# A change to a kernel

A Trainium2 kernel in raw Bass. Each change is traced through the code before it is run; then its result is given, and at the end why.

## The inputs

From the reference program:

~~~python
kernel_name = 'mk_sandwich_d2_jaxref_r8_ec12b3'
~~~

The reference program's inputs, by name, type and shape:

~~~text
L0_attn_x: float32 [4, 512, 256]
L0_attn_rms_w: float32 [256]
L0_attn_wq: float32 [256, 256]
L0_attn_bq: float32 [256]
L0_attn_wk: float32 [256, 256]
L0_attn_bk: float32 [256]
L0_attn_wv: float32 [256, 256]
L0_attn_bv: float32 [256]
L0_attn_wo: float32 [256, 256]
L0_attn_bo: float32 [256]
L0_ffn_Wg: float32 [256, 8]
L0_ffn_w1: float32 [8, 256, 1024]
L0_ffn_w2: float32 [8, 1024, 256]
L1_attn_W_qkv: float32 [768, 256]
L1_attn_W_proj: float32 [256, 256]
L1_ffn_gate_w: float32 [8, 256]
L1_ffn_w_gate: float32 [8, 128, 256]
L1_ffn_w_up: float32 [8, 128, 256]
L1_ffn_w_down: float32 [8, 256, 128]
L1_ffn_sh_gate: float32 [256, 256]
L1_ffn_sh_up: float32 [256, 256]
L1_ffn_sh_down: float32 [256, 256]
L1_ffn_se_gate_w: float32 [1, 256]
~~~

## The kernel

This version passes the check below. Parts that the changes do not touch are left out, as marked.

~~~python
from contextlib import ExitStack
import numpy as np
import concourse.bass as bass
from concourse import mybir
F32 = mybir.dt.float32
BF16 = mybir.dt.bfloat16
F32R = mybir.dt.float32r
I32 = mybir.dt.int32
U32 = mybir.dt.uint32
ALU = mybir.AluOpType
ACT = mybir.ActivationFunctionType
AX_X = mybir.AxisListType.X
P = 128
BATCH, SEQ, D = 4, 512, 256
HEADS, HD = 16, 16
KC = D // P
TPB = SEQ // P
TILES = BATCH * TPB
PADT = 0
XT = TILES
GROUPS = 4
HPG = HEADS // GROUPS
# ... lines 23 to 25 left out
VW = 32
CLEAR = TPB
E0, FF, CAP = 8, 1024, 640
FC = FF // P
CT = CAP // P
# ... lines 31 to 36 left out
class Joining:
    def __init__(self, nc, ctx, keep, tag, then_stats=True):
        self.nc, self.keep, self.then_stats = nc, keep, then_stats
        sb = lambda n, shape: ctx.enter_context(nc.sbuf_tensor(f"{tag}_{n}", shape, F32))
        sem = lambda n: ctx.enter_context(nc.semaphore(f"{tag}_{n}"))
# ... lines 42 to 64 left out
    def normalise_tile(self, dve, k, n0, i):
        sub = self.keep["sub"]
# ... lines 67 to 73 left out
    def add(self, dve, k, n0):
        x, sub = self.keep["x"], self.keep["sub"]
# ... lines 76 to 95 left out
    def sub_root(self, pool, gate, k):
        held(pool, gate, self.var_ready, k * self.VARS + 1)
        self.nc.gpsimd.tensor_tensor(self.inv[:, :], self.var_eps[:, 0, :],
                                     self.minus_half[:, :].to_broadcast([P, TPB]), ALU.pow)\
            .then_inc(self.root_ready, 1)
    def x_root(self, pool, gate, k, n0):
        held(pool, gate, self.var_ready, k * 2 + 2)
        self.nc.gpsimd.tensor_tensor(self.keep["rstd"][:, bass.ds(n0, TPB)], self.var_eps[:, 1, :],
                                     self.minus_half[:, :].to_broadcast([P, TPB]), ALU.pow)\
            .then_inc(self.root_ready, 1)
PASSES = ((0, 0), (0, 1), (1, 0))
MAXES, PROBS = 11, 10
# ... lines 108 to 116 stand in the diff
def max_work(k):
    if k < 4:
        return [(k, 3, 0)]
# ... lines 120 to 123 left out
    return [(h, 0, h * P) for h in range(HPG)]
# ... lines 125 to 136 left out
def misc_plan(rope, q_tiles):
# ... lines 138 to 140 left out
    def early(name, T):
# ... lines 142 to 151 left out
        T = (b - 1) * GROUPS
# ... lines 153 to 166 left out
        T = (b + 1) * GROUPS
# ... lines 168 to 172 left out
    first = [("yt", 0, 0), ("yt", 0, 1)] + [("pr", 0, j) for j in project_order(rope)]
    values = [("v", 0, 0), ("v", 0, 1)]
    first = first + values if rope else first[:4] + values + first[4:]
# ... lines 176 to 189 left out
    order = first + sorted(start, key=lambda name: start[name]) + final
    fills_at, done_at = {}, {}
    for name in sorted(start, key=lambda name: start[name]):
        T, at = start[name]
        if name[0] in HALVED:
            fills_at.setdefault((T, at), []).append((name, 0))
            fills_at.setdefault((T, at + 1) if at + 1 < MAXES else (T + 1, 0), []).append((name, 1))
        else:
# ... lines 198 to 204 stand in the diff
    DIMS = HD // 2 if rope else HD
    SLOT = 32 if rope else 64
    Q_TILES = HPG * SLOT // P
    PER_TILE = HPG // Q_TILES
    ROWS = slice(2, 2 + 3 * DIMS)
    TILE_HEADS = P // DIMS
    PT = 2 * HEADS // TILE_HEADS
    x, sub, mean, rstd, rin = keep["x"], keep["sub"], keep["mean"], keep["rstd"], keep["rin"]
# ... lines 213 to 217 left out
    with ExitStack() as ctx:
        def sb(name, shape, dt=F32):
            return ctx.enter_context(nc.sbuf_tensor(f"a{layer}_{name}", shape, dt))
        def psum(name, shape, dt=F32):
            return ctx.enter_context(nc.psum_tensor(f"a{layer}_{name}", shape, dt))
        def sem(name):
            held_sems.append(nc.alloc_semaphore(name=f"a{layer}_{name}"))
            return held_sems[-1]
        if not rope:
            w_qk = sb("w_qk", [P, KC, 4, P])
            w_v, w_o = sb("w_v", [P, KC, D]), sb("w_o", [P, KC, D])
        identr = sb("identr", [P, P], F32R)
        if rope:
            w_qk, w_v, w_o, w_g, rms_w = early["qk"], early["v"], early["o"], early["g"], early["rms_w"]
            bias, bias_v, bias_o, rot = early["bias"], early["bias_v"], early["bias_o"], (early["rot1"], early["rot2"])
            part = [sb("part_q", [P, 2, SEQ]), sb("part_k", [P, 2, SEQ])]
# ... lines 234 to 246 stand in the diff
        o_t = sb("o_t", [P, KC, SEQ])
        stats, moments = sb("stats", [P, TPB, 6]), sb("moments", [P, 2, TPB, 2])
        var_eps, inv = sb("var_eps", [P, 2, TPB]), sb("inv", [P, TPB])
# ... lines 250 to 253 left out
        weights_in, cleared_rows, ones_in = sem("weights_in"), sem("cleared_rows"), sem("ones_in")
        mask_wide = sem("mask_wide")
        v_zeroed, v_ready, identr_ready = sem("v_zeroed"), sem("v_ready"), sem("identr_ready")
        y_first, y_ready = sem("y_first"), sem("y_ready")
        m_full, m_free = [[sem(f"{n}{i}") for i in range(M_BANKS)] for n in ("m_full", "m_free")]
        rotated, turned, hi_done, pieces = sem("rotated"), sem("turned"), sem("hi_done"), sem("pieces")
        pieces_out = [sem(f"pieces_out{i}") for i in range(2)]
        stacked = [sem(f"stacked{i}") for i in range(STACKS)]
# ... lines 262 to 269 left out
        q_zeroed = sem("q_zeroed")
# ... lines 271 to 281 left out
            before, ones = sb("before", [P, P], BF16), sb("ones", [P, P], BF16)
# ... lines 283 to 314 left out
        block = ctx.enter_context(nc.Block())
        @block.sync
        def _(sp):
# ... lines 318 to 320 left out
            def store_pieces(b, at):
                j = ORDER[at]
                sp.wait_ge(pieces, b * PT + (at + 1))
                rows = slice(0, 2) if j < PT // 2 else slice(0, 3, 2)
                rest = 2 if j < PT // 2 else 1
                sp.dma_start(scratch[b % 2, j, rows].rearrange("r p s -> p r s"),
                             hi[at % 2][:, :].bitcast(F32).unsqueeze(1).to_broadcast([P, 2, SEQ]))\
                  .then_inc(pieces_out[at % 2], 16)
                sp.dma_start(scratch[b % 2, j, rest], lo[at % 2][:, :].bitcast(F32)).then_inc(pieces_out[at % 2], 16)
            def load_stacks(t):
                b, g = divmod(t, GROUPS)
                if g % SHARED == 0:
                    for i in range(2):
# ... lines 334 to 340 stand in the diff
                    tile_no, at = divmod(g * HPG + h, TILE_HEADS)
                    base = h % PER_TILE * SLOT
                    rows = slice(base + ROWS.start, base + ROWS.stop)
                    for j, dst in ((tile_no, q_st[t % STACKS][rows, h // PER_TILE, :]),
                                   (PT // 2 + tile_no, k_st[t % STACKS][rows, h, :])):
                        src = scratch[b % 2, j].rearrange("r (d h) s -> r d h s", h=TILE_HEADS)
                        sp.dma_start(dst.bitcast(F32), src[:, :, at, :].rearrange("r d s -> (r d) s"))\
                          .then_inc(stacked[t % STACKS], 16)
            def clear_slots(first, last):
                for m in range(first, last):
# ... lines 351 to 362 left out
            for T in range(STEPS):
                b, g = divmod(T, GROUPS)
                if wide and g == 0:
                    if b > 0:
                        sp.wait_ge(wide_lo, b * len(wide))
# ... lines 368 to 373 left out
                if rope and T == 11:
                    sp.dma_start(w1["raw"][:, :, :], w["w1"][0].rearrange("(c p) f -> p c f", p=P)).then_inc(first_in, 16)
                if rope and T == 12:
                    sp.dma_start(w2["raw"][:, :, :], w["w2"][0].rearrange("(c p) d -> p c d", p=P)).then_inc(second_in, 16)
# ... lines 378 to 380 left out
                            store_pieces(b + 1, at)
            if rope:
# ... lines 383 to 390 stand in the diff
                    pool.wait_ge(n_chain, 5)
                elif i == 0:
                    pool.wait_ge(c_root[1], b + 1)
                if b == BATCH - 1 and i == 0 and rope:
                    pool.wait_ge(keep["cleared"], 16 * (E0 + 1) * -(-CT // CLEAR))
                nc.gpsimd.tensor_scalar(tile(sub, n), tile(x, n), mean[:, n:n + 1],
                                        (rin if rope else rstd)[:, n:n + 1], ALU.subtract, ALU.mult).then_inc(y_ready, 1)
            def causal(t, n):
# ... lines 399 to 401 left out
                nc.gpsimd.affine_select(out=blocks, in_=blocks, compare_op=ALU.is_ge, fill=0.0, base=0,
                                        pattern=[[0, HPG], [1, P]], channel_multiplier=-1).then_inc(masked, 1)
            def turn(b, which):
                pool.wait_ge(rotated, b * 4 + 2 * which + 2)
                nc.gpsimd.tensor_tensor(part[which][:, 0, :], part[which][:, 0, :], part[which][:, 1, :],
                                        ALU.add).then_inc(turned, 1)
            def lower(b, which):
                pool.wait_ge(hi_done, b * 2 + which + 1)
                nc.gpsimd.tensor_tensor(lo[which][:, :], part[which][:, 0, :], hi[which][:, :].bitcast(F32),
                                        ALU.subtract).then_inc(pieces, 1)
            def residual(b, i):
# ... lines 413 to 415 left out
                nc.gpsimd.tensor_scalar(resid[:, i, :], tile(x, n), mean[:, n:n + 1], rstd[:, n:n + 1],
                                        ALU.subtract, ALU.mult).then_inc(centred, 1)
# ... lines 418 to 432 left out
            def first_root(which):
                pool.wait_ge(n_var_ready, which + 1)
                nc.gpsimd.tensor_tensor((rstd, rin)[which][:, TPB:TILES], n_var[:, TPB:TILES],
                                        minus_half[:, :].to_broadcast([P, TILES - TPB]), ALU.pow).then_inc(n_root, 1)
# ... lines 437 to 445 left out
            def scatter(n):
# ... lines 447 to 449 left out
                for k in range(2):
                    nc.gpsimd.indirect_dma_start(
                        out=w["dispatched"][:, :], out_offset=bass.IndirectOffsetOnAxis(ap=put_at[:, k, n:n + 1], axis=0),
                        in_=sub[:, n, :], in_offset=None, bounds_check=SLOTS - 1, oob_is_err=False).then_inc(scattered, 16)
# ... lines 454 to 461 left out
            def combine_root(which, b):
                pool.wait_ge(c_var_ready[which], b + 1)
                out = (c_inv[:, :], rstd[:, b * TPB:(b + 1) * TPB])[which]
# ... lines 465 to 483 stand in the diff
                combine_root(0, 0)
                gather(TPB + 1)
# ... lines 486 to 522 left out
                        nc.gpsimd.tensor_tensor(w1["lo"][:, :, :], w1["raw"][:, :, :], w1["hi"][:, :, :].bitcast(F32),
                                                ALU.subtract).then_inc(first_lo, 1)
# ... lines 525 to 547 left out
            if rope:
# ... lines 549 to 552 left out
                pool.wait_ge(scattered, 16 * 2 * TILES)
        @block.scalar
        def _(act):
            def y_evac(b, c):
                name = ("yt", b, c)
                filled(act, name)
                if rope:
                    nc.scalar.mul(y_t[:, c, :], bank(name)[:, :], rms_w[:, c:c + 1]).then_inc(free(name), 1)
                else:
                    nc.scalar.copy(y_t[:, c, :], bank(name)[:, :]).then_inc(free(name), 1)
            def buffer_free(b, j):
                need(act, pieces_out[j % 2], 32 * (b * PT // 2 + j // 2))
            def upper(b, which):
                act.wait_ge(turned, b * 2 + which + 1)
                buffer_free(b, which)
                nc.scalar.copy(hi[which][:, :], part[which][:, 0, :]).then_inc(hi_done, 1)
            def upper_evac(b, j):
                name, at = ("pr", b, j), ORDER.index(j)
                filled(act, name)
                buffer_free(b, at)
                nc.scalar.copy(hi[at % 2][:, :], bank(name)[:, :]).then_inc(hi_done, 1)
# ... lines 574 to 580 stand in the diff
            def less_evac(t, n):
                name = ("nm", t, n)
                filled(act, name)
                nc.scalar.copy(q_less[:, n, :], bank(name)[:, :]).then_inc(free(name), 1)
            def o_evac(b, c):
                name = ("ot", b, c)
                filled(act, name)
                if rope:
                    nc.scalar.activation(o_t[:, c, :], bank(name)[:, :], ACT.Identity,
                                         bias=bias_v[:, c:c + 1]).then_inc(free(name), 1)
                else:
                    nc.scalar.copy(o_t[:, c, :], bank(name)[:, :]).then_inc(free(name), 1)
# ... lines 593 to 598 left out
            def route_evac(b, c):
# ... lines 600 to 603 left out
                nc.scalar.copy(ry_t[:, c, :], bank(name)[:, :]).then_inc(free(name), 1)
# ... lines 605 to 622 left out
            def level(which, like):
                shape = list(like.shape)
# ... lines 625 to 628 left out
            def clear_stack(i):
                nc.scalar.copy(k_st[i][:, :, :], level(0, k_st[i][:, :, :])).then_inc(cleared_rows, 1)
                nc.scalar.copy(q_st[i][:, :, :], level(0, q_st[i][:, :, :])).then_inc(q_zeroed, 1)
                act.wait_ge(cleared_rows, i + 1)
                for h in range(HPG):
                    base = h % PER_TILE * SLOT
                    rows = k_st[i][base:base + SLOT, h, :]
                    nc.scalar.copy(rows, keep["level"][base:base + SLOT, 1:2].to_broadcast([SLOT, SEQ])).then_inc(ones_in, 1)
            if not rope:
                clear_stack(0)
                nc.scalar.copy(nm[:, :, :, :], level(0, nm[:, :, :, :])).then_inc(v_zeroed, 1)
                for b in range(2):
                    for i in range(TPB):
                        nc.scalar.copy(v[:, b, i, :, HD:VW], level(0, v[:, b, i, :, HD:VW])).then_inc(v_zeroed, 1)
                act.wait_ge(v_zeroed, 2 * TPB + 1)
                for b in range(2):
                    last = nc.scalar.copy(v[:, b, :, :, HD:HD + 1].rearrange("p i h c -> p i (h c)"),
                                          level(1, v[:, b, :, :, HD:HD + 1].rearrange("p i h c -> p i (h c)")))
                last.then_inc(v_ready, 1)
                for i in range(1, STACKS):
                    clear_stack(i)
            if rope:
                act.wait_ge(keep["early_in"]["rms_w"], 16)
# ... lines 652 to 659 stand in the diff
                for j in ORDER[0:2]:
                    upper_evac(0, j)
            for i in range(2):
                v_evac(0, i)
# ... lines 664 to 669 stand in the diff
                    for name in DONE_AT.get((T, s), ()):
                        if name[0] == "nm":
                            less_evac(T - 1, name[2])
# ... lines 673 to 682 left out
                    if s == 6 and 0 <= T - 2 < STEPS:
# ... lines 684 to 686 left out
                        nc.scalar.copy(pv_sb[:, :], ps_pv[:, :]).then_inc(pv_copied, 1)
                    if rope and (T, s) in ((13, 6), (16, 9)):
                        route_exp((T - 13) // 3)
                    if rope and T == 13 and s == 6:
                        act.wait_ge(first_in, 16)
                        nc.scalar.copy(w1["hi"][:, :, :], w1["raw"][:, :, :]).then_inc(first_hi, 1)
# ... lines 693 to 712 left out
        def _(pe):
# ... lines 714 to 831 left out
            for i in range(TPB):
                pe.wait_ge(y_first, i + 1)
# ... lines 834 to 838 left out
            for name in FIRST[KC:]:
                if rope and name in (("pr", 0, 0), ("v", 0, 0)):
                    pe.wait_ge(keep["early_in"]["qk" if name[0] == "pr" else "v"], 16)
                fill_whole(name)
            if rope:
                for n in ("o", "g"):
                    pe.wait_ge(keep["early_in"][n], 16)
            pe.wait_ge(identr_ready, 1)
            for T in range(STEPS + 2):
# ... lines 848 to 854 stand in the diff
                    if prob_at(T, s):
                        prob_unit(*prob_at(T, s))
                    for name, half in FILLS_AT.get((T, s), ()):
# ... lines 858 to 872 left out
        @block.vector
        def _(dve):
            def first_rows():
                for i in range(TPB):
                    nc.vector.tensor_scalar(tile(sub, i), tile(x, i), mean[:, i:i + 1], (rin if rope else rstd)[:, i:i + 1],
                                            ALU.subtract, ALU.mult).then_inc(y_first, 1)
            def small_constants():
                nc.vector.tensor_copy(identr[:, :], ident[:, :]).then_inc(identr_ready, 1)
# ... lines 881 to 898 stand in the diff
                if j % 2 == 0:
                    need(dve, pieces, (b - 1) * 2 + j // 2 + 1)
                nc.vector.scalar_tensor_tensor(part[j // 2][:, j % 2, :], bank(name)[:, :], bias[:, j:j + 1],
# ... lines 902 to 907 stand in the diff
                nc.vector.tensor_tensor(lo[at % 2][:, :], bank(name)[:, :], hi[at % 2][:, :].bitcast(F32),
                                        ALU.subtract).then_inc(free(name), 1)
                dve.wait_ge(free(name), FILL[name][1] + 1)
                dve.sem_inc(pieces, 1)
            def project_evac(b, j):
                if rope:
                    rotate(b, j)
                else:
                    lower_evac(b, j)
            def unit_max(t, k):
# ... lines 918 to 920 left out
                if k < 8:
# ... lines 922 to 925 left out
                    nc.vector.tensor_tensor_reduce(masked_s[n % 2][:, 0:wd], ps[:, 0:wd], mask_f[:, SEQ - wd:SEQ], -1.0,
                                                   -NEG, ALU.add, ALU.min, nmax[:, t % 2, i, h:h + 1]).then_inc(a_free, 1)
# ... lines 928 to 1043 left out
            def place(b):
# ... lines 1045 to 1058 left out
                after(nc.vector.tensor_tensor(far[:, :, at], far[:, :, at], slot[:, :, at], ALU.add))
                after(nc.vector.tensor_copy(put_at[:, :, at], far[:, :, at]))
                dve.sem_inc(slots_ready, 1)
            def weigh(b):
                at = slice(b * TPB, (b + 1) * TPB)
                dve.wait_ge(exp_done, b + 1)
                after(nc.vector.tensor_reduce(total[:, at], expd[:, at, 0:E0], AX_X, ALU.add))
                after(nc.vector.reciprocal(inv_total[:, at], total[:, at]))
                nc.vector.tensor_tensor(gates[:, 0, at], expd[:, at, E0], inv_total[:, at], ALU.mult)
                after(nc.vector.tensor_tensor(gates[:, 1, at], expd[:, at, E0 + 1], inv_total[:, at], ALU.mult))
# ... lines 1069 to 1075 stand in the diff
                    last = nc.vector.bn_stats(n_stats[:, n, :], tile(x, n))
                last.then_inc(n_chain, 1)
                dve.wait_ge(n_chain, 1)
                for n in range(TPB, TILES):
                    last = nc.vector.bn_aggr(n_moments[:, n, :], n_stats[:, n, :])
                last.then_inc(n_chain, 1)
                dve.wait_ge(n_chain, 2)
# ... lines 1083 to 1094 stand in the diff
                n = b * TPB + i
                dve.wait_ge(gathered[n % DEEP], 32 * (n // DEEP + 1))
                nc.vector.tensor_scalar(rows2[n % DEEP][:, 0, :], rows2[n % DEEP][:, 0, :], gates[:, 0, n:n + 1], None,
                                        ALU.mult).then_inc(scaled_done, 1)
                dve.wait_ge(scaled_done, n + 1)
                nc.vector.scalar_tensor_tensor(tile(sub, n), rows2[n % DEEP][:, 1, :], gates[:, 1, n:n + 1],
                                               rows2[n % DEEP][:, 0, :], ALU.mult, ALU.add).then_inc(summed, 1)
                dve.wait_ge(summed, n + 1)
                nc.vector.bn_stats(c_stats[:, i, :], tile(sub, n)).then_inc(c_stats_done[0], 1)
            def combine_variance(which, b):
# ... lines 1105 to 1111 left out
                nc.vector.tensor_scalar(c_var[:, which, :], c_moments[:, which, :, 1], EPS, None,
                                        ALU.add).then_inc(c_var_ready[which], 1)
            def combine_normalise(b, i):
# ... lines 1115 to 1117 left out
                nc.vector.tensor_scalar(tile(sub, n), tile(sub, n), c_moments[:, 0, i, 0:1], c_inv[:, i:i + 1],
                                        ALU.subtract, ALU.mult).then_inc(c_normed, 1)
            def combine_add(b):
                n0 = b * TPB
                dve.wait_ge(c_normed, n0 + TPB)
                nc.vector.tensor_tensor(x[:, n0:n0 + TPB, :], x[:, n0:n0 + TPB, :], sub[:, n0:n0 + TPB, :],
                                        ALU.add).then_inc(c_joined, 1)
# ... lines 1125 to 1128 left out
            def evac(name):
                kind, b, n = name
                if kind == "pr":
                    project_evac(b, n)
                elif kind == "out" and rope:
                    out_evac(b, n)
                elif kind == "otr":
                    o_norm(b)
                elif kind == "lg":
                    choose_top(b)
                elif kind == "rk":
# ... lines 1140 to 1153 stand in the diff
                    combine_sum(0, i)
                combine_variance(0, 0)
                for i in range(TPB):
# ... lines 1157 to 1178 left out
                dve.wait_ge(v_ready, 1)
# ... lines 1180 to 1265 left out
            else:
                dve.wait_ge(x_root, 1)
                for i in range(TPB):
                    nc.vector.tensor_scalar(tile(sub, i), tile(x, i), mean[:, i:i + 1], rstd[:, i:i + 1], ALU.subtract,
                                            ALU.mult).then_inc(y_first, 1)
# ... lines 1271 to 1280 stand in the diff
            def load_rows(b):
                sp.dma_start(x[:, PADT + b * TPB:PADT + (b + 1) * TPB, :],
                             x_in[b].rearrange("(n p) d -> p n d", p=P)).then_inc(keep["x_loaded"][b], 16)
            load_rows(0)
            for n in EARLY:
# ... lines 1286 to 1302 stand in the diff
            for m in (ident, identb):
                nc.gpsimd.affine_select(out=m[:, :], in_=m[:, :], compare_op=ALU.not_equal, fill=1.0, base=0,
                                        pattern=[[-1, P]], channel_multiplier=1).then_inc(built, 1)
            nc.gpsimd.affine_select(out=keep["mask_q"][:, :], in_=keep["mask_q"][:, :], compare_op=ALU.is_ge, fill=NEG,
                                    base=0, pattern=[[-1, P]], channel_multiplier=1).then_inc(built, 1)
def norm_phase(nc, keep):
    x, mean, rstd, rin = keep["x"], keep["mean"], keep["rstd"], keep["rin"]
    lo, hi = 0, TPB
    with ExitStack() as ctx:
        def sb(n, shape, dt=F32):
            return ctx.enter_context(nc.sbuf_tensor(f"norm_{n}", shape, dt))
        def sem(n):
            return ctx.enter_context(nc.semaphore(f"norm_{n}"))
# ... lines 1316 to 1320 left out
        block = ctx.enter_context(nc.Block())
        @block.gpsimd
        def _(pool):
            for r, out in enumerate((rstd, rin)):
                pool.wait_ge(var_ready, r + 1)
                nc.gpsimd.tensor_tensor(out[:, lo:hi], var_eps[:, :], minus_half[:, :].to_broadcast([P, TPB]),
                                        ALU.pow).then_inc(root_ready, 1)
        @block.vector
        def _(dve):
            done = [0]
            def after(ins):
                done[0] += 1
                ins.then_inc(chain, 1)
                dve.wait_ge(chain, done[0])
            for n in range(TPB):
                if n % TPB == 0:
                    dve.wait_ge(keep["x_loaded"][n // TPB], 16)
                last = nc.vector.bn_stats(stats[:, n, :], x[:, lo + n, :])
            after(last)
            for n in range(TPB):
                last = nc.vector.bn_aggr(moments[:, n, :], stats[:, n, :])
            after(last)
            nc.vector.tensor_scalar(var_eps[:, :], moments[:, :, 1], EPS, None, ALU.add).then_inc(var_ready, 1)
            after(nc.vector.tensor_copy(mean[:, lo:hi], moments[:, :, 0]))
            dve.wait_ge(root_ready, 1)
            after(nc.vector.tensor_tensor(mean_sq[:, :], moments[:, :, 1], rstd[:, lo:hi], ALU.mult))
            after(nc.vector.tensor_tensor(mean_sq[:, :], mean_sq[:, :], rstd[:, lo:hi], ALU.mult))
            nc.vector.tensor_scalar(var_eps[:, :], mean_sq[:, :], EPS, None, ALU.add).then_inc(var_ready, 1)
            dve.wait_ge(root_ready, 2)
            after(nc.vector.tensor_tensor(rin[:, lo:hi], rin[:, lo:hi], rstd[:, lo:hi], ALU.mult))
def keep_all(nc, ctx):
    def sb(name, shape, dt=F32):
        return ctx.enter_context(nc.sbuf_tensor(f"kept_{name}", shape, dt))
    return {"x": sb("x", [P, XT, D]), "sub": sb("sub", [P, XT, D]), "mean": sb("mean", [P, XT]),
# ... lines 1355 to 1357 left out
            "gate": ctx.enter_context(nc.semaphore("gate"))}
# ... lines 1359 to 1369 left out
def expert_phase(nc, keep, w, w1, w2):
    ident = keep["ident"]
    PAIR = 2
# ... lines 1373 to 1376 left out
    with ExitStack() as ctx:
        def sb(n, shape, dt=F32):
            return ctx.enter_context(nc.sbuf_tensor(f"exp_{n}", shape, dt))
        def sem(n):
            return ctx.enter_context(nc.semaphore(f"exp_{n}"))
        def banks(n, count):
            return [ctx.enter_context(nc.psum_tensor(f"exp_ps_{n}{i}", [P, SEQ], F32)) for i in range(count)]
        rows = [sb(f"rows{i}", [P, CT, D]) for i in range(PAIR)]
        x_t = [sb(f"x_t_{n}", [P, KC * CAP], F32R) for n in ("hi", "lo")]
        h = [sb(f"h_{n}", [P, FC, CAP], F32R) for n in ("hi", "lo")]
# ... lines 1387 to 1412 left out
        block = ctx.enter_context(nc.Block())
        @block.sync
        def _(sp):
            for p in range(PAIR):
                sp.sem_inc(stored[p], 16)
            sp.sem_inc(w2_in, 16)
            load_rows(sp, 0, 0)
            sp.wait_ge(rows_in[0], 16)
            load_rows(sp, 1, 1)
            load_weights(sp, "w1", w1, w1_in, 1)
            sp.wait_ge(t_full, T_FILLS)
            load_rows(sp, 2, 0)
            with sp.Fori(0, E0 // PAIR - 1) as it:
                for p in range(PAIR):
                    e = it * PAIR + p
                    held(sp, gate, w2_ready, e + 1)
                    load_weights(sp, "w2", w2, w2_in, e + 1)
                    held(sp, gate, t_full, fills(it, p, T_FILLS, 2 * T_FILLS))
                    load_rows(sp, e + 3, 1 - p)
                    held(sp, gate, w1_ready, e + 2)
                    load_weights(sp, "w1", w1, w1_in, e + 2)
                    store(sp, it, p)
            sp.wait_ge(w2_ready, E0 - 1)
            load_weights(sp, "w2", w2, w2_in, E0 - 1)
            sp.wait_ge(w1_ready, E0)
            sp.sem_inc(w1_in, 16)
            store(sp, E0 // PAIR - 1, 0)
            for n in range(O_FILLS):
                cols = slice(n * SEQ, min((n + 1) * SEQ, CT * D))
                sp.wait_ge(o_free, E0 * O_FILLS - O_FILLS + n + 1 + O_BANKS)
                sp.dma_start(results[(E0 - 1) * CAP:E0 * CAP, :].rearrange("(p t) d -> p (t d)", t=CT)[:, cols],
                             out[PAIR - 1][:, cols]).then_inc(stored[PAIR - 1], 16)
            sp.wait_ge(stored[0], 16 * (E0 // PAIR + 1))
            sp.wait_ge(stored[PAIR - 1], 16 * (E0 // PAIR + O_FILLS))
        @block.gpsimd
        def _(pool):
            pool.sem_inc(w1_ready, 1)
            def lower(of, hi_ready, count, ready):
                held(pool, gate, hi_ready, count)
                nc.gpsimd.tensor_tensor(of["lo"][:, :, :], of["raw"][:, :, :], of["hi"][:, :, :].bitcast(F32),
                                        ALU.subtract).then_inc(ready, 1)
            with pool.Fori(0, E0 // PAIR) as it:
                for p in range(PAIR):
                    lower(w2, w2_hi_ready, it * PAIR + (p + 1), w2_ready)
                    lower(w1, w1_hi_ready, it * PAIR + (p + 1), w1_ready)
        @block.scalar
        def _(act):
            def t_upper(it, p, n):
                src, dst = t_block(n)
                act.wait_ge(t_full, fills(it, p, T_FILLS, n + 1))
                nc.scalar.copy(x_t[0][:, dst], ps_t[(p * T_FILLS + n) % T_BANKS][:, src]).then_inc(t_hi, 1)
            def upper(of, loaded, count, ready):
                act.wait_ge(loaded, count)
                nc.scalar.copy(of["hi"][:, :, :], of["raw"][:, :, :]).then_inc(ready, 1)
            for n in range(T_FILLS):
                t_upper(0, 0, n)
            with act.Fori(0, E0 // PAIR) as it:
                for p in range(PAIR):
                    for n in range(U_FILLS):
                        f, half = divmod(n, 2)
                        act.wait_ge(u_full, fills(it, p, U_FILLS, n + 1))
                        nc.scalar.activation(h[0][:, f, half * HALF:(half + 1) * HALF],
                                             ps_u[n % U_BANKS][:, 0:HALF], ACT.Relu).then_inc(u_hi, 1)
                        if n == W2_AT:
                            upper(w2, w2_in, it * 32 + 16 * (p + 1), w2_hi_ready)
                    t_upper(it, p + 1, 0)
                    upper(w1, w1_in, it * 32 + 16 * (p + 1), w1_hi_ready)
                    for n in range(1, T_FILLS):
                        t_upper(it, p + 1, n)
        @block.vector
        def _(dve):
# ... lines 1484 to 1516 left out
        def _(pe):
# ... lines 1518 to 1567 left out
def dense_phase(nc, keep, w, wide, out):
    x, sub, mean, rstd, ident = keep["x"], keep["sub"], keep["mean"], keep["rstd"], keep["ident"]
# ... lines 1570 to 1575 left out
    with ExitStack() as ctx:
        def sb(n, shape, dt=F32):
            return ctx.enter_context(nc.sbuf_tensor(f"dense_{n}", shape, dt))
        def psum(n, shape, dt=F32):
            return ctx.enter_context(nc.psum_tensor(f"dense_{n}", shape, dt))
        def sem(n):
            return ctx.enter_context(nc.semaphore(f"dense_{n}"))
        def pair(n, shape):
            return [sb(f"{n}_{part}", shape, F32R) for part in ("hi", "lo")]
# ... lines 1585 to 1590 left out
        diff, two = sb("diff", [P, 2, TPB]), sb("two", [P, 2, TPB])
# ... lines 1592 to 1611 left out
        block = ctx.enter_context(nc.Block())
        @block.sync
        def _(sp):
            sp.dma_start(w_r_raw[:, :, :], w["r"]).then_inc(w_in, 16)
            sp.dma_start(w_down_raw[:, :, :], w["down"]).then_inc(down_in, 16)
            for b in range(BATCH):
                sp.wait_ge(join.joined, b + 1)
                sp.dma_start(out[b].rearrange("(n p) d -> p n d", p=P),
                             x[:, b * TPB:(b + 1) * TPB, :]).then_inc(stored, 16)
            sp.wait_ge(stored, 16 * BATCH)
        @block.gpsimd
        def _(pool):
            nc.gpsimd.iota(numbers[:, :], [[1, E1]], base=0, channel_multiplier=0,
                           allow_small_or_imprecise_dtypes=True).then_inc(consts, 1)
            nc.gpsimd.memset(mix_parts[:, :, :].bitcast(F32), 0.0).then_inc(parts_clear, 1)
            nc.gpsimd.tensor_tensor(select[:, :, :], ident[:, 0:NE].unsqueeze(2).to_broadcast([P, NE, P]),
                                    ident[:, LO_AT:LO_AT + NE].unsqueeze(2).to_broadcast([P, NE, P]),
                                    ALU.add).then_inc(selects, 1)
            for m in range(BLOCKS + 1):
                b, n = divmod(m, HB)
                if m < HB:
                    pool.wait_ge(down_hi, n + 1)
                    nc.gpsimd.tensor_tensor(w_down[1][:, n, :], w_down_raw[:, n, :], w_down[0][:, n, :].bitcast(F32),
                                            ALU.subtract).then_inc(down_lo, 1)
                if m > 0:
                    pool.wait_ge(h_hi, m)
                    nc.gpsimd.tensor_tensor(h[1][:, (m - 1) % H_BUFS, :], mixed[(m - 1) % 2][:, :],
                                            h[0][:, (m - 1) % H_BUFS, :].bitcast(F32), ALU.subtract).then_inc(h_lo, 1)
                if n in (0, 1) and b + 1 < BATCH:
                    for i in range(2 * n, 2 * n + 2):
                        at = (b + 1) * TPB + i
                        nc.gpsimd.tensor_scalar(sub[:, at, :], x[:, at, :], mean[:, at:at + 1], rstd[:, at:at + 1],
                                                ALU.subtract, ALU.mult).then_inc(y_ready, 1)
                if m == 4:
                    late.sub_root(pool, gate, 0)
                if m == 9:
                    late.x_root(pool, gate, 0, late_row)
                if n == 5 and 0 < b < BATCH:
                    join.sub_root(pool, gate, b - 1)
            join.sub_root(pool, gate, BATCH - 1)
        @block.scalar
        def _(act):
# ... lines 1654 to 1701 left out
        def _(pe):
# ... lines 1703 to 1791 left out
        def _(dve):
# ... lines 1793 to 1844 left out
            for m in range(BLOCKS + 1):
# ... lines 1846 to 1883 left out
                if 0 < b < BATCH:
# ... lines 1885 to 1889 left out
                    if n == 6:
                        for i in range(TPB):
                            join.normalise_tile(dve, b - 1, (b - 1) * TPB, i)
                        join.add(dve, b - 1, (b - 1) * TPB)
            dve.wait_ge(out_done, BATCH * 2)
            join.all_on_vector(dve, BATCH - 1, (BATCH - 1) * TPB)
def program(nc, io, out):
    with ExitStack() as ctx:
        keep = keep_all(nc, ctx)
        scratch = [nc.dram_tensor(f"scratch{i}", (2, n, 3, P, SEQ), F32, kind="Internal").ap() for i, n in enumerate((2, 4))]
        dispatched = nc.dram_tensor("dispatched", ((E0 + 1) * CAP, D), F32, kind="Internal").ap()
# ... lines 1901 to 1907 stand in the diff
        with ExitStack() as moe:
            w1 = {part: moe.enter_context(nc.sbuf_tensor(f"w1_{part}", [P, KC, FF], F32 if part == "raw" else F32R))
                  for part in ("raw", "hi", "lo")}
            w2 = {"raw": moe.enter_context(nc.sbuf_tensor("w2_raw", [P, FC, D], F32))}
            experts = {n[3:]: a for n, a in io.items() if n.startswith("m0_")} | {"dispatched": dispatched,
# ... lines 1913 to 1922 stand in the diff
                                  for part in ("hi", "lo"))) for n in ("gate", "up")]
        attention_phase(nc, keep, {n[3:]: a for n, a in io.items() if n.startswith("a1_")}
                        | {"scratch": scratch[1], "results": results}, 1, route, wide=wide)
        dense_phase(nc, keep, {n[3:]: a for n, a in io.items() if n.startswith("m1_")}, wide, out)
def laid_out(inputs):
    a = {n: np.asarray(v) for n, v in inputs.items()}
    even, odd, every = list(range(0, HD, 2)), list(range(1, HD, 2)), list(range(HEADS))
    g = {n[len("L0_attn_"):]: v for n, v in a.items() if n.startswith("L0_attn_")}
# ... lines 1931 to 1950 left out
def kernel(**inputs):
# ... lines 1952 to 1955 left out
    io = {n[3:]: nc.dram_tensor(n, v.shape, mybir.dt.from_np(v.dtype), kind="ExternalInput").ap()
# ... lines 1957 to 1960 left out
~~~

## The check

Each version is built for the chip and then run in the instruction-level simulator with its race detector on. The run must end, and the outputs must be finite and agree with the reference within bounds. A version can fail by a data race, a semaphore race, a deadlock, NaN or inf, wrong values, a read of memory that it has not written, or a refusal by the build. The simulator fills memory that was never written with NaN and refuses most reads of bytes that still belong to an earlier tile. The race detector takes semaphore waits and drains, with what follows from them, as order. Queue order serves between TensorE's matmuls and transposes, except in the row-tile case below; on another engine it does not order a compute instruction's write after an earlier compute instruction's read, whatever the distance. It also counts as data races, when nothing orders them, two engines on one PSUM bank and 32-partition quadrant, reads included; two matmuls from different row tiles of one tiling mode into one bank and quadrant; and two Pool instructions in which different Q7 cores both read or both write the same 16 partitions, the cores being counted from each operand's start partition. A wait on an engine's compute instruction covers its earlier compute instructions. Most reads of SBUF or PSUM bytes last written under another tensor's name are refused, padding included.

## Change 1, to the kernel above

~~~diff
--- before.py
+++ after.py
@@ -108,9 +108,14 @@
 LAG = 3
 A_BANKS, B_BANKS, M_BANKS = 3, 2, 2
 STACKS = 3
-EARLY = {"qk": [P, KC, 4, P], "rms_w": [P, KC], "bias": [P, 4], "rot1": [P, SEQ], "rot2": [P, SEQ], "v": [P, KC, D],
-         "bias_v": [P, KC], "bias_o": [P, D], "o": [P, KC, D], "g": [P, KC, E0]}
+EARLY = {"qk": [P, KC, 4, P], "rms_w": [P, KC], "bias": [P, 4], "rot1": [P, SEQ], "rot2": [P, SEQ]}
+SECOND = {"v": [P, KC, D], "bias_v": [P, KC], "bias_o": [P, D], "o": [P, KC, D], "g": [P, KC, E0]}
 DEEP = 2 * TPB
+def stack_buffers(sb, rope):
+    q_tiles = HPG * (32 if rope else 64) // P
+    return {"q_st": [sb(f"q_st{i}", [P, q_tiles, SEQ], F32R) for i in range(STACKS)],
+            "k_st": [sb(f"k_st{i}", [P, HPG, SEQ], F32R) for i in range(STACKS)],
+            "v": sb("v", [P, 2, TPB, HEADS, VW]), "nm": sb("nm", [P, q_tiles, TPB, P], F32R)}
 def need(eng, sem, count):
     if count > 0:
         eng.wait_ge(sem, count)
@@ -198,7 +203,7 @@
             fills_at.setdefault((T, at), []).append((name, 0))
         done_at.setdefault(done[name], []).append(name)
     return {name: (n % M_BANKS, n // M_BANKS) for n, name in enumerate(order)}, first, final, fills_at, done_at
-def attention_phase(nc, keep, w, layer, route, w1=None, w2=None, early=None, wide=None):
+def attention_phase(nc, keep, w, layer, route, w1=None, w2=None, early=None, stacks=None, wide=None):
     wide = wide or []
     rope = layer == 0
     scale = 2 * float(HD) ** -0.5 if rope else float(D) ** -0.5
@@ -234,13 +239,11 @@
             resid = sb("resid", [P, TPB, D])
         y_t = sb("y_t", [P, KC, SEQ])
         hi, lo = [[sb(f"{n}{i}", [P, SEQ], F32R) for i in range(2)] for n in ("hi", "lo")]
-        q_st = [sb(f"q_st{i}", [P, Q_TILES, SEQ], F32R) for i in range(STACKS)]
-        k_st = [sb(f"k_st{i}", [P, HPG, SEQ], F32R) for i in range(STACKS)]
+        stacks = stacks or stack_buffers(sb, rope)
+        q_st, k_st, v, nm = stacks["q_st"], stacks["k_st"], stacks["v"], stacks["nm"]
         q_less = sb("q_less", [P, Q_TILES, SEQ], F32R)
-        v = sb("v", [P, 2, TPB, HEADS, VW])
         probs = sb("probs", [P, PROBS, SEQ])
         nmax = sb("nmax", [P, 2, TPB, HPG])
-        nm = sb("nm", [P, Q_TILES, TPB, P], F32R)
         pv_sb = sb("pv_sb", [P, SEQ])
         mask_f, masked_s = sb("mask_f", [P, SEQ]), [sb(f"masked_s{i}", [P, SEQ]) for i in range(2)]
         rsum = sb("rsum", [P, TPB, HPG])
@@ -334,7 +337,7 @@
                         sp.wait_ge(pieces_out[i], 16 * b * PT + 32 * (g // SHARED + 1))
                 if t >= STACKS:
                     sp.wait_ge(b_full, (t - STACKS + 1) * PROBS)
-                else:
+                elif not rope:
                     sp.wait_ge(q_zeroed, t + 1)
                     sp.wait_ge(ones_in, (t + 1) * HPG)
                 for h in range(HPG):
@@ -383,8 +386,6 @@
                 sp.wait_ge(second_in, 16)
         @block.gpsimd
         def _(pool):
-            def clear_rows(i):
-                nc.gpsimd.memset(k_st[i][:, :, :].bitcast(F32), 0.0).then_inc(cleared_rows, 1)
             def normalise(b, i):
                 n = b * TPB + i
                 if i == 0 and rope:
@@ -465,19 +466,14 @@
                 nc.gpsimd.tensor_tensor(out, c_var[:, which, :], minus_half[:, :].to_broadcast([P, TPB]),
                                         ALU.pow).then_inc(c_root[which], 1)
             if rope:
-                pool.wait_ge(keep["early_in"]["bias_o"], 16)
-                pool.wait_ge(y_first, TPB)
-                for i in range(STACKS):
-                    clear_rows(i)
+                first_root(0)
                 turn(0, 0)
                 lower(0, 0)
-                turn(0, 1)
-                lower(0, 1)
-                first_root(0)
                 first_root(1)
                 for i in range(TPB):
                     normalise(1, i)
                 route_tables()
+                pool.wait_ge(keep["early_in"]["bias_o"], 16)
             else:
                 for n in range(TPB + 1):
                     gather(n)
@@ -574,7 +570,7 @@
             def v_evac(b, i):
                 name = ("v", b, i)
                 filled(act, name)
-                if b < 2 and i == 0:
+                if not rope and b < 2 and i == 0:
                     act.wait_ge(v_ready, 1)
                 nc.scalar.copy(v[:, b % 2, 2 * i:2 * i + 2, :, 0:HD],
                                bank(name)[:, :].rearrange("p (i h d) -> p i h d", i=2, d=HD)).then_inc(free(name), 1)
@@ -652,8 +648,6 @@
             for c in range(KC):
                 y_evac(0, c)
             if rope:
-                act.wait_ge(keep["early_in"]["bias_v"], 16)
-            if rope:
                 upper(0, 0)
                 upper(0, 1)
             else:
@@ -664,6 +658,8 @@
             if not rope:
                 for j in ORDER[2:4]:
                     upper_evac(0, j)
+            else:
+                act.wait_ge(keep["early_in"]["bias_v"], 16)
             for T in range(STEPS + 2):
                 b, g = divmod(T, GROUPS)
                 for s in range(MAXES):
@@ -848,7 +844,7 @@
                 for s in range(MAXES):
                     if T < STEPS:
                         if s == 0:
-                            if T < STACKS:
+                            if not rope and T < STACKS:
                                 pe.wait_ge(ones_in, (T + 1) * HPG)
                             pe.wait_ge(stacked[T % STACKS], 16 * 2 * HPG * (T // STACKS + 1))
                         max_unit(T, s)
@@ -881,18 +877,6 @@
                 nc.vector.memset(mask_f[:, 0:SEQ - P], 0.0).then_inc(mask_wide, 1)
                 nc.vector.tensor_copy(mask_f[:, SEQ - P:SEQ], mask_q[:, :]).then_inc(mask_wide, 1)
                 dve.wait_ge(mask_wide, 2)
-            def constants():
-                small_constants()
-                nc.vector.memset(nm[:, :, :, :].bitcast(F32), 0.0).then_inc(v_zeroed, 1)
-                nc.vector.memset(v[:, :, :, :, HD:VW], 0.0).then_inc(v_zeroed, 1)
-                dve.wait_ge(v_zeroed, 2)
-                nc.vector.memset(v[:, :, :, :, HD:HD + 1], 1.0).then_inc(v_ready, 1)
-            def stack_rows(i):
-                nc.vector.memset(q_st[i][:, :, :].bitcast(F32), 0.0).then_inc(q_zeroed, 1)
-                dve.wait_ge(cleared_rows, i + 1)
-                for h in range(HPG):
-                    base = h % PER_TILE * SLOT
-                    nc.vector.memset(k_st[i][base:base + SLOT, h, :].bitcast(F32), 1.0).then_inc(ones_in, 1)
             def rotate(b, j):
                 name = ("pr", b, j)
                 filled(dve, name)
@@ -902,6 +886,15 @@
                                                rot[j % 2][:, :], ALU.add, ALU.mult).then_inc(free(name), 1)
                 dve.wait_ge(free(name), FILL[name][1] + 1)
                 dve.sem_inc(rotated, 1)
+            def turn_first():
+                dve.wait_ge(rotated, 4)
+                dve.wait_ge(turned, 1)
+                nc.vector.tensor_tensor(part[1][:, 0, :], part[1][:, 0, :], part[1][:, 1, :], ALU.add).then_inc(turned, 1)
+            def lower_first():
+                dve.wait_ge(hi_done, 2)
+                dve.wait_ge(pieces, 1)
+                nc.vector.tensor_tensor(lo[1][:, :], part[1][:, 0, :], hi[1][:, :].bitcast(F32),
+                                        ALU.subtract).then_inc(pieces, 1)
             def lower_evac(b, j):
                 name, at = ("pr", b, j), ORDER.index(j)
                 dve.wait_ge(hi_done, b * PT + at + 1)
@@ -1069,7 +1062,7 @@
                 after(nc.vector.tensor_tensor(gates[:, :, at], gates[:, :, at], fits[:, :, at], ALU.mult))
                 after(nc.vector.tensor_tensor(slot[:, :, at], slot[:, :, at], fits[:, :, at], ALU.mult))
                 after(nc.vector.tensor_copy(get_at[:, :, at], slot[:, :, at]))
-            def first_norms():
+            def first_variance():
                 for n in range(TPB, TILES):
                     if n % TPB == 0:
                         dve.wait_ge(keep["x_loaded"][n // TPB], 16)
@@ -1083,12 +1076,16 @@
                 at = slice(TPB, TILES)
                 nc.vector.tensor_scalar(n_var[:, at], n_moments[:, at, 1], EPS, None, ALU.add).then_inc(n_var_ready, 1)
                 nc.vector.tensor_copy(mean[:, at], n_moments[:, at, 0])
+            def first_square():
+                at = slice(TPB, TILES)
                 dve.wait_ge(n_root, 1)
                 nc.vector.tensor_tensor(n_sq[:, at], n_moments[:, at, 1], rstd[:, at], ALU.mult).then_inc(n_chain, 1)
                 dve.wait_ge(n_chain, 3)
                 nc.vector.tensor_tensor(n_sq[:, at], n_sq[:, at], rstd[:, at], ALU.mult).then_inc(n_chain, 1)
                 dve.wait_ge(n_chain, 4)
                 nc.vector.tensor_scalar(n_var[:, at], n_sq[:, at], EPS, None, ALU.add).then_inc(n_var_ready, 1)
+            def first_scale():
+                at = slice(TPB, TILES)
                 dve.wait_ge(n_root, 2)
                 nc.vector.tensor_tensor(rin[:, at], rin[:, at], rstd[:, at], ALU.mult).then_inc(n_chain, 1)
             def combine_sum(b, i):
@@ -1140,14 +1137,18 @@
                     place(b)
             if rope:
                 first_rows()
-                constants()
-                for i in range(STACKS):
-                    stack_rows(i)
+                small_constants()
+                first_variance()
                 for n in ("bias", "rot1", "rot2"):
                     dve.wait_ge(keep["early_in"][n], 16)
-                for j in range(4):
+                for j in range(2):
                     project_evac(0, j)
-                first_norms()
+                first_square()
+                for j in range(2, 4):
+                    project_evac(0, j)
+                turn_first()
+                lower_first()
+                first_scale()
             else:
                 small_constants()
                 for i in range(TPB):
@@ -1271,10 +1272,13 @@
                 dve.wait_ge(y_first, 2 * TPB)
     nc.clear_and_free_semaphores(held_sems)
     nc.all_engine_barrier()
-def setup_phase(nc, keep, x_in, early, w):
+def setup_phase(nc, keep, x_in, early, stacks, w):
     x, ident, identb = keep["x"], keep["ident"], keep["identb"]
     with ExitStack() as ctx:
         filled, built = ctx.enter_context(nc.semaphore("filled")), ctx.enter_context(nc.semaphore("built"))
+        rows_zeroed = [ctx.enter_context(nc.semaphore(f"rows_zeroed{i}")) for i in range(STACKS)]
+        ones_put, pads_zeroed = ctx.enter_context(nc.semaphore("ones_put")), ctx.enter_context(nc.semaphore("pads_zeroed"))
+        q_st, k_st, v, nm = stacks["q_st"], stacks["k_st"], stacks["v"], stacks["nm"]
         block = ctx.enter_context(nc.Block())
         @block.sync
         def _(sp):
@@ -1286,17 +1290,38 @@
                 sp.dma_start(early[n].ap(), w[n]).then_inc(keep["early_in"][n], 16)
             for b in range(1, BATCH):
                 load_rows(b)
+            for n in SECOND:
+                sp.dma_start(early[n].ap(), w[n]).then_inc(keep["early_in"][n], 16)
         @block.scalar
         def _(act):
-            act.wait_ge(built, 1)
+            act.wait_ge(built, 3)
             nc.scalar.activation(keep["first"][:, :], keep["minus_half"][:, :], ACT.Exp).then_inc(keep["table_in"], 1)
             act.wait_ge(keep["table_in"], 1)
+            for i in (0, 2):
+                act.wait_ge(rows_zeroed[i], 1)
+                for h in range(HPG):
+                    rows = slice(h * 32, h * 32 + 32)
+                    nc.scalar.copy(k_st[i][rows, h, :], keep["level"][rows, 1:2].to_broadcast([32, SEQ])).then_inc(ones_put, 1)
+        @block.vector
+        def _(dve):
+            nc.vector.memset(k_st[0][:, :, :].bitcast(F32), 0.0).then_inc(rows_zeroed[0], 1)
+            nc.vector.memset(nm[:, :, :, :].bitcast(F32), 0.0).then_inc(pads_zeroed, 1)
+            for i in range(STACKS):
+                nc.vector.memset(q_st[i][:, :, :].bitcast(F32), 0.0).then_inc(pads_zeroed, 1)
+            nc.vector.memset(v[:, :, :, :, HD:VW], 0.0).then_inc(pads_zeroed, 1)
+            dve.wait_ge(pads_zeroed, 2 + STACKS)
+            nc.vector.memset(v[:, :, :, :, HD:HD + 1], 1.0).then_inc(pads_zeroed, 1)
+            dve.wait_ge(rows_zeroed[1], 1)
+            for h in range(HPG):
+                nc.vector.memset(k_st[1][h * 32:h * 32 + 32, h, :].bitcast(F32), 1.0).then_inc(ones_put, 1)
         @block.gpsimd
         def _(pool):
             nc.gpsimd.memset(keep["minus_half"][:, :], -0.5).then_inc(built, 1)
-            nc.gpsimd.memset(keep["sub"][:, TILES - CLEAR:TILES, :], 0.0).then_inc(built, 1)
             nc.gpsimd.memset(keep["level"][:, 0:1], 0.0).then_inc(built, 1)
             nc.gpsimd.memset(keep["level"][:, 1:2], 1.0).then_inc(built, 1)
+            for i in (1, 2):
+                nc.gpsimd.memset(k_st[i][:, :, :].bitcast(F32), 0.0).then_inc(rows_zeroed[i], 1)
+            nc.gpsimd.memset(keep["sub"][:, TILES - CLEAR:TILES, :], 0.0).then_inc(built, 1)
             for buf in (ident, identb, keep["mask_q"]):
                 nc.gpsimd.memset(buf[:, :], 0.0).then_inc(filled, 1)
             pool.wait_ge(filled, 3)
@@ -1901,7 +1926,7 @@
         results = nc.dram_tensor("results", (SLOTS, D), F32, kind="Internal").ap()
         keep["cleared"] = ctx.enter_context(nc.semaphore("cleared"))
         keep["x_loaded"] = [ctx.enter_context(nc.semaphore(f"x_loaded{b}")) for b in range(BATCH)]
-        keep["early_in"] = {n: ctx.enter_context(nc.semaphore(f"early_{n}")) for n in EARLY}
+        keep["early_in"] = {n: ctx.enter_context(nc.semaphore(f"early_{n}")) for n in EARLY | SECOND}
         keep["table_in"] = ctx.enter_context(nc.semaphore("table_in"))
         route = {"gates": ctx.enter_context(nc.sbuf_tensor("gates", [P, 2, TILES], F32)),
                  "get_at": ctx.enter_context(nc.sbuf_tensor("get_at", [P, 2, TILES], U32))}
@@ -1913,10 +1938,12 @@
                                                                                  "results": results}
             first = {n[3:]: a for n, a in io.items() if n.startswith("a0_")} | experts | {"scratch": scratch[0]}
             with ExitStack() as soon:
-                early = {n: soon.enter_context(nc.sbuf_tensor(f"early_{n}", shape, F32)) for n, shape in EARLY.items()}
-                setup_phase(nc, keep, io["x"], early, first)
+                early = {n: soon.enter_context(nc.sbuf_tensor(f"early_{n}", shape, F32))
+                         for n, shape in (EARLY | SECOND).items()}
+                stacks = stack_buffers(lambda n, shape, dt=F32: soon.enter_context(nc.sbuf_tensor(f"a0_{n}", shape, dt)), True)
+                setup_phase(nc, keep, io["x"], early, stacks, first)
                 norm_phase(nc, keep)
-                attention_phase(nc, keep, first, 0, route, w1, w2, early)
+                attention_phase(nc, keep, first, 0, route, w1, w2, early, stacks)
             w2 |= {part: moe.enter_context(nc.sbuf_tensor(f"w2_{part}", [P, FC, D], F32R)) for part in ("hi", "lo")}
             expert_phase(nc, keep, experts, w1, w2)
         wide = [(io[f"m1_{n}"], *(ctx.enter_context(nc.sbuf_tensor(f"w_{n}_{part}", [P, KC, HB * H1], F32R))
~~~

### Trace

1. Hunks in order.
- `EARLY` splits into `EARLY` and `SECOND`; `stack_buffers` makes `q_st`, `k_st`, `v`, `nm`.
- `attention_phase` gains `stacks` and takes those four buffers from it, or makes them.
- SP's `q_zeroed` and `ones_in` waits become layer 1 only.
- Pool loses `clear_rows`, the `y_first` wait, `turn(0, 1)` and `lower(0, 1)`; `first_root` calls and the `bias_o` wait move.
- ACT's `v_ready` wait becomes layer 1 only; the `bias_v` wait moves past `v_evac`. PE's `ones_in` wait becomes layer 1 only.
- DVE loses `constants` and `stack_rows`, gains `turn_first` and `lower_first`; `first_norms` splits in three.
- `setup_phase` gains a vector block, ACT ones, Pool memsets, `rows_zeroed`, `ones_put`, `pads_zeroed`, and the `SECOND` loads. `program` passes all this.

2. Shapes and names. For rope, `q_tiles = 4*32//128 = 1`; for layer 1, `4*64//128 = 2`. These equal `Q_TILES`. Layer 0 names are `a0_q_st0` and so on, from the lambda; `attention_phase` does not make them again, because `stacks or ...` sees a non-empty dict. Layer 1 passes `None` and falls back to its own `sb`. The four buffers and the early ones live through attention as before, so the attention total is unchanged. Setup holds far less.

3. Setup zeroing of `k_st`. DVE clears `k_st[0]` with `rows_zeroed[0]`; Pool clears 1 and 2. Could ones land before the zeros? ACT does `act.wait_ge(rows_zeroed[i], 1)` for 0 and 2, and DVE does `dve.wait_ge(rows_zeroed[1], 1)`. Each of these semaphores has one increment. The ones go to partitions `h*32` to `h*32+31`, block h. The removed loop had base `h % 4 * 32`, the same rows. DMA later overwrites rows 2 to 25 of each slot.

4. ACT sources. `level[:, 1:2]` must be written before ACT copies it. Pool now increments `built` after `minus_half`, `level` column 0, `level` column 1, and ACT waits for 3. The `sub` memset increments after those, from the same engine. A value of 3 therefore covers all three writes. Could another engine supply a `built` count? The printed increments are all Pool's.

5. `v` and `nm`. `pads_zeroed` gains 1 from `nm`, 3 from `q_st`, 1 from `v[HD:VW]`: 5. The wait is `2 + STACKS = 5`, after which the column `HD` is set to 1.0. This same-engine overwrite is ordered. Columns 0 to 15 of `v` are left to `v_evac`. All the added memset outputs are 4-byte SBUF operands. DVE memsets have no SBUF inputs, so the two-input quadrant rule does not arise.

6. Does anything order setup writes with attention's accesses? SP's stack DMA for t below 3 now has no wait on zeroing, and PE reads the ones rows. Setup, norm and attention are separate `nc.Block()`s. `small_constants` reads Pool's `ident` on DVE behind norm's `root_ready` waits, which later Pool compute instructions raise, and norm's Pool reads its own `minus_half`, written before its `pool.wait_ge(filled, 3)`; so these two reads do not show what the block end covers. ACT, DVE and Pool issue their new writes within setup's block. Their temporary semaphores are released after it. The Trainium skill does not say how a block ends; a full join would order the new writes before attention's accesses.

7. Pool and DVE start, looking for a cycle. DVE: `first_rows` gives `y_first` 4, then `first_variance` waits `x_loaded` 1 to 3, moves `n_chain` to 2 and `n_var_ready` to 1. Pool `first_root(0)` passes and gives `n_root` 1. DVE evacuates pr 0 and 1: `rotated` 2. Pool `turn(0, 0)` waits for 2, giving `turned` 1. ACT `upper(0, 0)` gives `hi_done` 1; Pool `lower(0, 0)` gives `pieces` 1. DVE `first_square` needs `n_root` 1, already posted, and gives `n_chain` 4, `n_var_ready` 2. Pool `first_root(1)` gives `n_root` 2. DVE evacuates pr 2 and 3: `rotated` 4. `turn_first` gives `turned` 2, ACT gives `hi_done` 2, `lower_first` gives `pieces` 2, `first_scale` gives `n_chain` 5, which releases `normalise(1, 0)`.
PE can refill its two misc banks, since pr 0 and 1 are freed before any DVE wait on Pool. No cycle appears.

8. Does the second `n_var` write race with Pool's first read? `first_square` starts with `dve.wait_ge(n_root, 1)`, posted by that read's instruction. `mean[:, at]` is copied before the `n_chain` 5 increment on the same engine, so Pool's `normalise` is covered. The removed `y_first` wait guarded nothing printed: roots write columns 4 to 15 while `first_rows` reads 0 to 3.

9. Two engines now increment `turned` and `pieces`. Could a wait be met by the wrong one? `turn_first` waits `turned` 1 before its increment; `lower_first` waits `pieces` 1. Later Pool `turn(1, 0)` waits `rotated` 6, posted by DVE behind `lower_first` in its stream, with the completion wait on `free(name)`. So counts 1, 2, 3 stay ordered. SP's `store_pieces(0, 0)` and `(0, 1)` wait 1 and 2.

10. Data in the moved half. `lower_first` reads `part[1]` after its own `turn_first`; `hi_done` 2 comes from ACT, which waited `turned` 2, so the read-after-write has a semaphore chain rather than queue order. `rotate(1, 2)` overwrites `part[1]` after `pieces` 2, and `rotate(1, 0)` overwrites `part[0]` after `pieces` 1. `lo[1]` is rewritten by Pool at `hi_done` 4; ACT there waited `pieces_out[1]` at `32*(1*2//2) = 32`, after both stores of the piece.

11. `SECOND` loads. PE waits `v` before `("v", 0, 0)`, and `o` and `g` before the step loop. ACT waits `bias_v` before the loop; `v_evac` does not read it. Pool waits `bias_o` before its later residual work. The reader of `bias_o` is not printed; a reader behind `centred` would be covered.

12. Orphaned waits. In layer 0 `v_ready`, `v_zeroed`, `q_zeroed`, `ones_in` and `cleared_rows` are never incremented now. Printed waits in SP, ACT and PE are guarded. One remains: `dve.wait_ge(v_ready, 1)` near line 1179. It has the indent of the `else` body holding `combine_variance(0, 0)`, and the only printed branch before it is that `else`. If it is there, layer 1's ACT supplies it through `last.then_inc(v_ready, 1)`. The 22 lines between are left out, so a later rope branch is not excluded and would hang.

13. Weighing. No printed race, miscount or illegal operand was found. The riskiest new access is `lower_first` reading `part[1]` and `hi[1]`, closed by `dve.wait_ge(hi_done, 2)`; the mixed `pieces` increments are closed by `dve.wait_ge(pieces, 1)`. The residual risk is a hang on an orphaned semaphore in unseen lines. The forecast is a pass.

Verdict before the run: it passes the check (chance of passing: 77 in 100).

### Result

The version passed the check. It also gave the right result on a Trainium2 chip.

## Why change 1 passed

A near version failed with a data race:

~~~text
RaceCondition: Serialization hazard (Pool instruction with Q7 core 2 writing SBUF partitions 32-47 then Pool instruction with Q7 core 0 writing SBUF partitions 32-47): the earlier instruction is Pool instruction #16 and engine Pool is only synchronized with Pool instructions through #12 when the current instruction issues; two Q7 cores both reading, or both writing, the same 16 SBUF partitions at the same time can corrupt data and hang the Pool engine (seen on trn2 hardware). Make the Pool engine wait for the earlier instruction's completion before it issues the current one.
Earlier instruction:
[cut]
~~~

From that version to this one:

~~~diff
--- before.py
+++ after.py
@@ -1305,6 +1305,5 @@
         @block.vector
         def _(dve):
-            for i in (0, 2):
-                nc.vector.memset(k_st[i][:, :, :].bitcast(F32), 0.0).then_inc(rows_zeroed[i], 1)
+            nc.vector.memset(k_st[0][:, :, :].bitcast(F32), 0.0).then_inc(rows_zeroed[0], 1)
             nc.vector.memset(nm[:, :, :, :].bitcast(F32), 0.0).then_inc(pads_zeroed, 1)
             for i in range(STACKS):
@@ -1313,4 +1312,7 @@
             dve.wait_ge(pads_zeroed, 2 + STACKS)
             nc.vector.memset(v[:, :, :, :, HD:HD + 1], 1.0).then_inc(pads_zeroed, 1)
+            dve.wait_ge(rows_zeroed[1], 1)
+            for h in range(HPG):
+                nc.vector.memset(k_st[1][h * 32:h * 32 + 32, h, :].bitcast(F32), 1.0).then_inc(ones_put, 1)
         @block.gpsimd
         def _(pool):
@@ -1318,5 +1320,6 @@
             nc.gpsimd.memset(keep["level"][:, 0:1], 0.0).then_inc(built, 1)
             nc.gpsimd.memset(keep["level"][:, 1:2], 1.0).then_inc(built, 1)
-            nc.gpsimd.memset(k_st[1][:, :, :].bitcast(F32), 0.0).then_inc(rows_zeroed[1], 1)
+            for i in (1, 2):
+                nc.gpsimd.memset(k_st[i][:, :, :].bitcast(F32), 0.0).then_inc(rows_zeroed[i], 1)
             nc.gpsimd.memset(keep["sub"][:, TILES - CLEAR:TILES, :], 0.0).then_inc(built, 1)
             for buf in (ident, identb, keep["mask_q"]):
@@ -1328,7 +1331,4 @@
             nc.gpsimd.affine_select(out=keep["mask_q"][:, :], in_=keep["mask_q"][:, :], compare_op=ALU.is_ge, fill=NEG,
                                     base=0, pattern=[[-1, P]], channel_multiplier=1).then_inc(built, 1)
-            pool.wait_ge(rows_zeroed[1], 1)
-            for h in range(HPG):
-                nc.gpsimd.memset(k_st[1][h * 32:h * 32 + 32, h, :].bitcast(F32), 1.0).then_inc(ones_put, 1)
 def norm_phase(nc, keep):
     x, mean, rstd, rin = keep["x"], keep["mean"], keep["rstd"], keep["rin"]
~~~

The easiest break is in `setup_phase`: putting ones into `k_st[1]` block by block after clearing it. The message's rule is that two Pool instructions must not let different Q7 cores both write the same 16 partitions without a Pool wait between them. Cores count from each operand's start partition.

The near version did this on Pool, after the affine selects. For h = 1, `k_st[1][h * 32:h * 32 + 32, h, :]` starts at partition 32, so core 0 writes 32-47. In a 128-partition operand starting at 0, core 2 writes them. Its `pool.wait_ge(rows_zeroed[1], 1)` covered the early `k_st[1]` memset, not the later selects. Instruction #16 is likely one of those selects; the header names no tensor, but the h = 0 memset spans only 32 partitions and has no core 2 share there.

Here the ones for `k_st[1]` are DVE memsets behind `dve.wait_ge(rows_zeroed[1], 1)`, and those for `k_st[0]` and `k_st[2]` are ACT copies behind `act.wait_ge(rows_zeroed[i], 1)`. Every printed Pool write left in setup starts at partition 0, so each core keeps its own 16 partitions. Clearing `k_st[2]` on Pool keeps that mapping. The waits order zeros before ones, and the run and the chip run both came out right.

The trace in hindsight. The forecast was right. Step 3 decided most: it ties the ones on ACT and DVE to the `rows_zeroed` waits. Step 5 confirms the five `pads_zeroed` increments, and steps 7 to 10 follow the split start to `n_chain` 5, `turned` 2 and `pieces` 2. The trace never checked the Q7 core mapping of the added and remaining Pool memsets, which is where the near version failed. Step 12 rested on left-out lines, and step 6 on how a block ends; the pass settles that no orphaned `v_ready` wait hangs layer 0 and that the checker sees setup's writes as ordered.

To carry over. When memsets of 32-partition blocks are placed among full-height Pool instructions, map each operand's Q7 cores from its start partition and check that a Pool wait covers the latest overlapping instruction, or that the blocks run on another engine behind a wait on the clearing.
